# A change to a kernel

A Trainium2 kernel in raw Bass. Each change is traced through the code before it is run; then its result is given, and at the end why.

## The inputs

From the reference program:

~~~python
kernel_name = 'mk_flamingo_gated_d2_seqx_r2_a54e1a'
~~~

The reference program's inputs, by name, type and shape:

~~~text
x: float32 [8, 224, 512]
ctx_1024: float32 [8, 750, 512]
mask_BxSxS2_bf1: bool [8, 224, 750]
g_xattn: float32 [2]
g_ffn: float32 [2]
L0_xattn_Wq: float32 [512, 512]
L0_xattn_Wk: float32 [512, 512]
L0_xattn_Wv: float32 [512, 512]
L0_xattn_Wo: float32 [512, 512]
L0_ffn_w1: float32 [2048, 512]
L0_ffn_conv_w: float32 [2048, 1, 3]
L0_ffn_conv_b: float32 [2048]
L0_ffn_w2: float32 [512, 2048]
L1_xattn_Wq: float32 [512, 512]
L1_xattn_Wkv: float32 [512, 1024]
L1_xattn_Wo: float32 [512, 512]
L1_ffn_w_gate: float32 [1408, 512]
L1_ffn_w_up: float32 [1408, 512]
L1_ffn_w_down: float32 [512, 1408]
~~~

## The kernel

This version passes the check below. Parts that the changes do not touch are left out, as marked.

~~~python
from contextlib import ExitStack
import concourse.bass as bass
from concourse import mybir
F32 = mybir.dt.float32
BF16 = mybir.dt.bfloat16
I32 = mybir.dt.int32
U8 = mybir.dt.uint8
ALU = mybir.AluOpType
ACT = mybir.ActivationFunctionType
AX = mybir.AxisListType
P = 128
B, S, D, M = 8, 224, 512, 750
HALF = S // 2
KC = D // P
# ... lines 15 to 20 left out
class Chain:
    def __init__(self, eng, sem):
        self.eng, self.sem, self.base, self.k = eng, sem, 0, 0
    def link(self, ins):
        ins.then_inc(self.sem, 1)
        self.k += 1
        self.eng.wait_ge(self.sem, self.base + self.k)
    def enter_loop(self, i, per_turn):
        self.before = self.base + self.k
        self.per_turn = per_turn
        self.base, self.k = i * per_turn + self.before, 0
    def leave_loop(self, turns):
        assert self.k == self.per_turn, ("links in a turn", self.k)
        self.base, self.k = self.before + turns * self.per_turn, 0
def inverse_root(link, v, y, t):
# ... lines 36 to 39 left out
    for _ in range(3):
# ... lines 41 to 48 left out
class Item:
    def __init__(self, index, parity, last=None):
        self.index, self.parity, self.number = index, parity, last
    def __add__(self, n):
        if self.number is not None:
            return Item(self.index + n, (self.parity + n) % 2, self.number + n)
        return Item(self.index + n, (self.parity + n) % 2)
    def __eq__(self, other):
        return self.number is not None and self.number == other.number
    def exists(self):
        return self.number is None or 0 <= self.number < B
def cross_attention(nc, tag, x_in, x_out, ctx_t, weights, gate, masks, H):
    DK = D // H
    HC = H // KC
    G = HC // 2
    GROUPS = H // G
    VW = 2 * DK + 1
    scale = float(DK) ** -0.5
    stacked = DK == 32
    H2 = H // 2
    def quarter_units(q, b):
        kq = b + 1 if q < 3 else b + 2
        cc = (q + 1) % KC
        units = []
        if q == 3 and (b + 2).exists():
            units += [("X", 0, b + 2), ("X", 1, b + 2)]
        maxima = []
        if q == 2 and (b + 1).exists():
            maxima = [("M", 0, b + 1)]
        if q == 0 and b.exists() and b.number != 0 and stacked:
            maxima = [("M", 1, b)]
        chunk = [("K", (cc, 0), kq), ("K", (cc, 1), kq), ("Q", cc, kq)] if kq.exists() else []
        if q == 1 and (b + -1).exists():
            units += [("OT", 0, b + -1), ("OT", 1, b + -1)] + chunk + [("OP", 0, b + -1), ("OP", 1, b + -1)]
        else:
            units += chunk[:1] + maxima + chunk[1:] if stacked else maxima + chunk
        if (b + 1).exists():
            turn = ((0, 1, 2), (3,), (4, 5), ()) if stacked else ((0, 1), (2,), (3, 4, 5), ())
            units += [("V", j, b + 1) for j in turn[q]]
        return units
    def last_unit(q, b):
        return [("M", 1, b + 1)] if q == 3 and (b + 1).exists() and not stacked else []
    def slots_of(q, b):
        units = quarter_units(q, b)
        use = (2, 0) if len(units) <= 2 * HC else (2, 0, 1, 3)
        open_slots = sorted(4 * j + k for j in range(HC) for k in use)
        slots = [[] for _ in range(4 * HC)]
        at = [open_slots[i * len(open_slots) // len(units)] for i in range(len(units))]
        if q == 0 and not stacked and units and units[-1][0] == "V":
            at = [0, 1, 3, 6, 7][5 - len(units):]
        if units and units[0][0] == "OT" and not stacked:
            at[:2] = [0, 1]
        for slot, u in zip(at, units):
            slots[slot].append(u)
        return slots
    def prologue_steps(b):
        steps = [("X", 0, b), ("X", 1, b)]
        for cc in range(KC):
            steps += [("K", (cc, 0), b), ("K", (cc, 1), b), ("Q", cc, b)]
        for h in range(H):
            steps += [("heads", h, b)]
            steps += [("V", j, b) for j in range(NJ) if j * H // NJ == h]
            if h in (H2, H2 + 1):
                steps += [("X", h - H2, b + 1)]
            if h == H2 + 1:
                steps += [("M", 0, b)]
        return steps + [("M", 1, b), ("K", (0, 0), b + 1), ("K", (0, 1), b + 1), ("Q", 0, b + 1)]
    with ExitStack() as ctx:
        def sb(name, shape, dt):
# ... lines 118 to 125 stand in the diff
        k_tmp = sb("k_tmp", [P, 2, 2, M], BF16)
        q_tmp = sb("q_tmp", [P, 2, 2, S], BF16)
        k_st = sb("k_st", [P, 2, 16 * M], BF16)
        q_st = sb("q_st", [P, 2, 16 * S], BF16)
        v_st = sb("v_st", [P, 2, NJ, H, VW], BF16)
        p32 = sb("p32", [P, 2, NJ * S], F32)
# ... lines 132 to 134 left out
        xnT = sb("xnT", [P, 2, KC, S], BF16)
# ... lines 136 to 139 left out
        nm = sb("nm", [HALF, 2, H], F32)
        m_parts = sb("m_parts", [H2, 2, 3, S], BF16)
        o32 = sb("o32", [P, 2 if stacked else 1, 2, D], F32)
        o_lo = sb("o_lo", [P, 2, G, DK], F32)
        o_rec = sb("o_rec", [P, 2, G], F32)
        oT = sb("oT", [P, 2, KC, S], BF16)
# ... lines 146 to 149 left out
        if masks:
            ident_b = sb("ident_b", [P, P], BF16)
            carrier = sb("carrier", [P, 2], F32)
            mask8 = sb("mask8", [HALF, 2, M], U8)
            maskT8 = sb("maskT8", [MC, NJ, S], U8)
            mask_b = sb("mask_b", [HALF, 2, 2, M], BF16)
# ... lines 156 to 162 left out
        def fresh_queries(bank, k):
            t = bank.rearrange("p (c s) -> p c s", c=KC)
            return t[:, :, 0 if k == 0 else 2 * P - S:P]
        def maxima_banks(b, h, s):
            return (sm, psum[:, 0:2, :], psum[:, 2:4, :])[(2 * h + s) % 3] if b.number == 0 else sm
        w_in = [sem(f"w_in{n}") for n in range(4)]
        g_in, ctx_in, x_in_s, xres_in = sem("g_in"), sem("ctx_in"), sem("x_in"), sem("xres_in")
# ... lines 170 to 175 stand in the diff
        ctx_hi, ctx_split = sem("ctx_hi"), sem("ctx_split")
        xn_ready = sem("xn_ready")
        unit_mm, unit_hi, unit_done = sem("unit_mm"), sem("unit_hi"), sem("unit_done")
        st_ready, exp_done, phi_done, plo_done, pv_done = (
            sem("st_ready"), sem("exp_done"), sem("phi_done"), sem("plo_done"), sem("pv_done"))
        moments, roots = sem("moments"), sem("roots")
        sm_ready, sm_done, o_done = sem("sm_ready"), sem("sm_done"), sem("o_done")
# ... lines 183 to 189 stand in the diff
        class Units:
            def __init__(self, per_row=UBODY):
                self.base, self.k, self.per_row, self.start = 0, 0, per_row, 0
            def next(self):
                self.k += 1
                return self.base + self.k
            def bank(self):
                return banks[:, (self.start + self.k) % 2, :]
            def enter_loop(self, i):
                self.before = self.base + self.k
                self.base, self.k, self.start = self.before + i * (2 * self.per_row), 0, self.before
            def leave_loop(self):
                assert self.k == 2 * self.per_row, (self.k, self.per_row)
                self.base, self.k = self.before + PAIRS * 2 * self.per_row, 0
# ... lines 204 to 223 left out
        def k_stack(par, h, rows):
            return k_st[0:rows, par, h * M:(h + 1) * M]
        def q_stack(par, h, rows):
            return q_st[0:rows, par, h * S:(h + 1) * S]
# ... lines 228 to 233 left out
        block = ctx.enter_context(nc.Block())
        @block.sync
        def _(sp):
            def load_weights():
                for n in range(4):
                    stage = k_st[:, n // 2, :].bitcast(F32)[:, (n % 2) * KC * D:(n % 2 + 1) * KC * D]
                    sp.dma_start(stage.rearrange("p (c n) -> p c n", c=KC),
                                 weights[n].rearrange("(c p) n -> p c n", p=P)).then_inc(w_in[n], 16)
            sp.dma_start(g_sb[:, :], gate.partition_broadcast(P)).then_inc(g_in, 16)
            units = Units()
            def value(v):
                return v if isinstance(v, int) else sp.snap(v)
            def settle():
                sp.sem_inc(sp_steps, 1)
            def load_ctx(b, kh):
                at = 0 if b.number == 0 else value(b.index)
                if not (b.number == 0 and kh == 0):
                    sp.wait_ge(ctx_split, value(b.index * 2 + kh))
                    settle()
                sp.dma_start(c32[:, :, :], ctx_t[bass.ds(at, 1), :, :, kh * MK:(kh + 1) * MK].rearrange(
                    "o p c m -> p (o c) m")).then_inc(ctx_in, 16)
            def load_x(b):
                if b.number == 0:
                    at = 0
                else:
                    at = value(b.index)
                    sp.wait_ge(xn_ready, at)
                    settle()
                sp.dma_start(xin[:, :, :], x_in[bass.ds(at, 1), :, :, :].rearrange(
                    "o s p d -> p (o s) d")).then_inc(x_in_s, 16)
            def load_masks(b):
                if not masks:
                    return
                if b.number == 0:
                    at = 0
                else:
                    at, turned = value(b.index), value(b.index * 2)
# ... lines 271 to 276 left out
            def load_residual(b):
                at, sent = value(b.index), value(b.index * 32 + 1)
                sp.wait_ge(out_sent, sent)
                settle()
                sp.dma_start(xo[:, :, :], x_in[bass.ds(at, 1), :, :, :].rearrange(
                    "o s p d -> p (o s) d")).then_inc(xres_in, 16)
            def store(b, s, n_done):
                at, n_done = value(b.index), value(n_done)
                sp.wait_ge(unit_done, n_done)
# ... lines 286 to 302 stand in the diff
                    c0 = (0 if stacked else 8) + g * H2
                    dst = q_st[m_row + part:m_row + part + 1, b.parity, c0 * S:(c0 + H2) * S]
                    sp.dma_start(dst.rearrange("o (h s) -> o h s", h=H2),
                                 m_parts[:, g, part, :]).then_inc(m_in[g], 16)
            def after_unit(unit):
# ... lines 308 to 316 stand in the diff
                    store(b, k, n)
            def prologue(b):
                load_x(b + 1)
                load_ctx(b + 1, 0)
                for step in prologue_steps(b):
                    if step[0] == "heads":
                        if step[1] == 0:
                            load_masks(b + 1)
                        continue
                    if step == ("M", 1, b):
                        load_ctx(b + 1, 1)
                    after_unit(step)
            def quarter(q, b):
                if q == 2 and (b + 2).exists():
# ... lines 331 to 343 stand in the diff
            load_ctx(row, 0)
            load_weights()
            load_ctx(row, 1)
            load_masks(row)
            sp.wait_ge(w_hi, 4)
            sp.wait_ge(w_lo, 4)
            def enter(i):
                units.enter_loop(i)
            def leave():
                units.leave_loop()
# ... lines 354 to 356 left out
        def _(pool):
            chain = Chain(pool, pool_own)
            chain.link(nc.gpsimd.memset(ident[:, :], 0.0))
            nc.gpsimd.affine_select(out=ident[:, :], in_=ident[:, :], compare_op=ALU.not_equal, fill=1.0, base=0,
# ... lines 361 to 364 left out
            nc.gpsimd.memset(v_st[:, :, :, :, DK:DK + 1], 1.0).then_inc(preset, 1)
            def row_roots(b):
                v, y, t, half_v, eps, minus_half, three_halves = (root[:, k, :] for k in range(7))
                pool.wait_ge(moments, b.index + 1)
                if b.number != 0:
# ... lines 370 to 385 left out
            ones = k_st[m_row:m_row + 3, :, 0:16 * M] if stacked else k_st[m_row:m_row + 3, :, 8 * M:16 * M]
# ... lines 387 to 393 left out
            def quarter(q, b):
                if b.exists():
                    for h in range(q * HC, (q + 1) * HC):
                        if h == 2 * HC + HC // 2 and (b + 2).exists():
                            row_roots(b + 2)
                        hd = b.index * H + h
                        pool.wait_ge(phi_done, hd + 1)
                        if not (b.number == 0 and h < 2):
# ... lines 402 to 406 left out
        def _(act):
            units = Units()
            act.wait_ge(g_in, 16)
            nc.scalar.activation(tg[:, :], g_sb[:, :], ACT.Tanh).then_inc(gate_ready, 1)
            def split_weights():
                for n in range(4):
                    act.wait_ge(w_in[n], 16)
                    stage = k_st[:, n // 2, :].bitcast(F32)[:, (n % 2) * KC * D:(n % 2 + 1) * KC * D]
                    nc.scalar.activation(w_sb[:, n, 0, :, :].rearrange("p c n -> p (c n)"), stage,
                                         ACT.Copy).then_inc(w_hi, 1)
            def split_ctx(b, kh, after):
                if after is not None:
                    act.wait_ge(unit_mm, after)
                act.wait_ge(ctx_in, (b.index * 2 + kh + 1) * 16)
                nc.scalar.activation(chl[:, 0, :, kh * MK:(kh + 1) * MK], c32[:, :, :], ACT.Copy).then_inc(ctx_hi, 1)
            def mask_bias(b):
                if masks:
                    act.wait_ge(mask_in, (b.index + 1) * 16)
                    if b.number is None or b.number >= 2:
                        act.wait_ge(sm_done, (b.index - 1) * (2 * H))
                    nc.scalar.activation(mask_b[:, b.parity, :, :], mask8[:, :, :], ACT.Copy, scale=MASKED,
                                         bias=-MASKED).then_inc(mask_ready, 1)
            def mask_bias_t(b):
                if masks:
                    act.wait_ge(maskT_in, (b.index + 1) * 16)
                    if b.number is None or b.number >= 2:
                        act.wait_ge(st_ready, b.index * H)
                    nc.scalar.activation(maskT_b[:, b.parity, :, :], maskT8[:, :, :], ACT.Copy, scale=MASKED,
# ... lines 435 to 441 stand in the diff
                if kind == "OP":
                    return
                act.wait_ge(unit_mm, n)
                if kind == "K":
                    cc, kh = k
                    if b.number is None or b.number > 0 or cc >= 2:
                        moved = b.index + 1 if cc >= 2 else b.index
                        act.wait_ge(st_in[(cc - 2) % KC], moved * (N_ST_DMA * 16))
                    ins = nc.scalar.activation(k_tmp[:, cc % 2, 0, kh * MK:(kh + 1) * MK], bank[:, 0:MK], ACT.Copy)
                elif kind == "Q":
                    ins = nc.scalar.activation(q_tmp[:, k % 2, 0, :], bank[:, 0:S], ACT.Copy)
                elif kind == "V":
                    if k == 0 and (b.number is None or b.number >= 2):
                        act.wait_ge(pv_done, (b.index - 1) * H)
                    ins = nc.scalar.activation(v_st[0:MC, b.parity, k, :, 0:DK],
                                               bank[0:MC, :].rearrange("p (h d) -> p h d", h=H), ACT.Copy)
                elif kind == "X":
                    ins = nc.scalar.activation(xnT[:, 0, :, k * HALF:(k + 1) * HALF],
                                               bank[:, 0:KC * HALF].rearrange("p (c s) -> p c s", c=KC), ACT.Copy)
                elif kind == "M":
                    if b.number is None or b.number > 0:
                        act.wait_ge(m_in[k], b.index * 48)
                    ins = nc.scalar.activation(m_parts[:, k, 0, :], bank[0:H2, 0:S], ACT.Copy)
                else:
                    ins = nc.scalar.activation(oT[:, 0, :, k * P:min(S, (k + 1) * P)], fresh_queries(bank, k), ACT.Copy)
                ins.then_inc(unit_hi, 1)
            def exponentials(b, h):
                hd = b.index * H + h
                par = h % 2
                act.wait_ge(st_ready, H + hd + 1)
                early = b.number == 0 and h < 2
# ... lines 473 to 476 left out
            def exponentials_hi(b, h):
                hd = b.index * H + h
                par = h % 2
                act.wait_ge(exp_done, hd + 1)
                if not (b.number == 0 and h < 2):
                    act.wait_ge(pv_done, hd - 1)
                nc.scalar.activation(p_hl[0:MC, par, 0, :], p32[0:MC, par, :], ACT.Copy).then_inc(phi_done, 1)
            def prologue(b):
                split_ctx(b, 0, None)
                split_weights()
                split_ctx(b, 1, None)
                for step in prologue_steps(b):
# ... lines 489 to 491 left out
                            mask_bias_t(b)
                        continue
                    if step == ("M", 1, b):
                        split_ctx(b + 1, 0, units.k)
                    unit_hi_part(step)
# ... lines 497 to 518 stand in the diff
                    unit_hi_part(unit)
            walk(act.Fori, quarter, prologue, units.enter_loop, units.leave_loop)
        @block.vector
        def _(dve):
            own = Chain(dve, dve_own)
            link = Linker(nc, own)
            units = Units()
            his = Units(UBODY - 2)
            def split_weights():
                for n in range(4):
                    dve.wait_ge(w_hi, n + 1)
                    stage = k_st[:, n // 2, :].bitcast(F32)[:, (n % 2) * KC * D:(n % 2 + 1) * KC * D]
# ... lines 531 to 543 left out
                                                  ALU.subtract, ALU.mult)
                ins.then_inc(xn_ready, 1)
            def split_ctx(b, kh):
                cols = slice(kh * MK, (kh + 1) * MK)
                dve.wait_ge(ctx_hi, b.index * 2 + kh + 1)
                nc.vector.tensor_tensor(chl[:, 1, :, cols], c32[:, :, :], chl[:, 0, :, cols],
# ... lines 550 to 556 stand in the diff
                if kind == "OP":
                    dve.wait_ge(unit_mm, n)
                    dve.wait_ge(xres_in, (b.index + 1) * 16)
                    nc.vector.scalar_tensor_tensor(xo[:, k, :], bank[0:HALF, :], tg[0:HALF, 0:1], xo[:, k, :],
                                                   ALU.mult, ALU.add).then_inc(unit_done, 1)
                    return
                dve.wait_ge(unit_hi, his.next())
                if kind == "K":
                    cc, kh = k
                    cols = slice(kh * MK, (kh + 1) * MK)
                    ins = nc.vector.tensor_tensor(k_tmp[:, cc % 2, 1, cols], bank[:, 0:MK],
                                                  k_tmp[:, cc % 2, 0, cols], ALU.subtract)
                elif kind == "Q":
                    ins = nc.vector.tensor_tensor(q_tmp[:, k % 2, 1, :], bank[:, 0:S], q_tmp[:, k % 2, 0, :],
                                                  ALU.subtract)
                elif kind == "V":
                    ins = nc.vector.tensor_tensor(v_st[0:MC, b.parity, k, :, DK + 1:VW],
                                                  bank[0:MC, :].rearrange("p (h d) -> p h d", h=H),
                                                  v_st[0:MC, b.parity, k, :, 0:DK], ALU.subtract)
                elif kind == "X":
                    cols = slice(k * HALF, (k + 1) * HALF)
                    ins = nc.vector.tensor_tensor(xnT[:, 1, :, cols],
                                                  bank[:, 0:KC * HALF].rearrange("p (c s) -> p c s", c=KC),
                                                  xnT[:, 0, :, cols], ALU.subtract)
                elif kind == "OT":
                    cols = slice(k * P, min(S, (k + 1) * P))
                    ins = nc.vector.tensor_tensor(oT[:, 1, :, cols], fresh_queries(bank, k), oT[:, 0, :, cols],
                                                  ALU.subtract)
                elif kind == "M":
                    rest = bank[0:H2, 0:S]
                    link(nc.vector.tensor_tensor(rest, rest, m_parts[:, k, 0, :], ALU.subtract))
                    link(nc.vector.tensor_copy(m_parts[:, k, 1, :], rest))
                    ins = nc.vector.tensor_tensor(m_parts[:, k, 2, :], rest, m_parts[:, k, 1, :], ALU.subtract)
                ins.then_inc(unit_done, 1)
            def maximum(b, h, s):
                dve.wait_ge(sm_ready, (b.index * H + h) * 2 + s + 1)
                out = nm[:, s, h:h + 1]
                sm_ = maxima_banks(b, h, s)
                if masks:
                    if h == 0 and s == 0:
                        dve.wait_ge(mask_ready, b.index * 2 + 1)
                    if b.number is None:
                        nc.vector.memset(carrier[:, s:s + 1], 0.0)
                    ins = nc.vector.tensor_tensor_reduce(
                        out=sm_[0:HALF, 0:2, 0:MK], in0=sm_[0:HALF, 0:2, 0:MK],
                        in1=mask_b[:, b.parity, s, :].rearrange("p (k m) -> p k m", k=2), scale=-1.0,
# ... lines 603 to 606 left out
            def outputs(b, g):
                dve.wait_ge(pv_done, b.index * H + (g + 1) * G)
                acc = ob[:, 0:2 * G * VW].rearrange("p (s g v) -> p s g v", s=2, g=G)
                link(nc.vector.tensor_copy(o_lo[:, :, :, :], acc[:, :, :, DK + 1:VW]))
                link(nc.vector.reciprocal(o_rec[:, :, :], acc[:, :, :, DK]))
                link(nc.vector.tensor_tensor(acc[:, :, :, 0:DK], acc[:, :, :, 0:DK], o_lo[:, :, :, :], ALU.add))
                dst = o32[:, b.parity if stacked else 0, :, g * G * DK:(g + 1) * G * DK].rearrange("p s (g d) -> p s g d", g=G)
                nc.vector.tensor_tensor(dst, acc[:, :, :, 0:DK], o_rec[:, :, :].unsqueeze(3).broadcast_to(
                    [P, 2, G, DK]), ALU.mult).then_inc(o_done, 1)
            def prologue(b):
                row_moments(b)
                normalise(b)
                split_ctx(b, 0)
                split_weights()
                split_ctx(b, 1)
                dve.wait_ge(gate_ready, 1)
                for step in prologue_steps(b):
                    if step == ("K", (0, 0), b):
                        row_moments(b + 1)
                        normalise(b + 1)
                    if step[0] == "heads":
                        for s in range(2):
                            maximum(b, step[1], s)
                        continue
                    if step == ("M", 1, b):
# ... lines 632 to 645 stand in the diff
                    if (b + 1).exists():
                        maximum(b + 1, h, 0)
                    if (h - 1) % G == 0:
                        row, done = (b, h - 2) if h >= 2 else (b + -1, H - 2 + h)
                        if row.exists():
                            outputs(row, done // G)
# ... lines 652 to 662 stand in the diff
                own.enter_loop(i, 2 * LINKS)
                units.enter_loop(i)
                his.enter_loop(i)
            def leave():
                own.leave_loop(PAIRS)
                units.leave_loop()
# ... lines 669 to 672 left out
        def _(pe):
            units = Units()
            pe.sem_inc(st_ready, H)
            pe.wait_ge(preset, 2)
            pe.wait_ge(w_lo, 4)
            def project(out, w_n, w_cols, moving, m_cols, moving_is_w=False):
                for c in range(KC):
                    for n, (a, t) in enumerate(SPLIT_TERMS):
# ... lines 681 to 684 left out
                        ins = nc.tensor.matmul(out, lhs, rhs, start=(c == 0 and n == 0),
                                               stop=(c == KC - 1 and n == 2))
                return ins
            def unit_products(unit):
                kind, k, b = unit
                n = units.next()
                bank = units.bank()
                if kind in ("K", "V"):
                    kh = k[1] if kind == "K" else k * 2 // NJ
                    pe.wait_ge(ctx_split, b.index * 2 + kh + 1)
                if kind == "X" and k == 0:
                    pe.wait_ge(xn_ready, b.index + 1)
                if kind == "OT" and k == 0:
                    pe.wait_ge(o_done, (b.index + 1) * GROUPS)
                if kind == "M":
                    pe.wait_ge(sm_done, (b.index * H + (k + 1) * H2) * 2)
                if kind == "OP" and k == 0:
# ... lines 702 to 704 left out
                if kind == "K":
                    cc, kh = k
                    ins = project(bank[:, 0:MK], 1, slice(cc * P, (cc + 1) * P), chl,
                                  slice(kh * MK, (kh + 1) * MK))
                elif kind == "Q":
                    ins = project(bank[:, 0:S], 0, slice(k * P, (k + 1) * P), xnT, slice(0, S))
                elif kind == "V":
                    ins = project(bank[0:MC, :], 2, slice(0, D), chl, slice(k * MC, (k + 1) * MC), True)
                elif kind == "OP":
                    ins = project(bank[0:HALF, :], 3, slice(0, D), oT, slice(k * HALF, (k + 1) * HALF), True)
                elif kind == "M":
# ... lines 716 to 718 left out
                elif kind == "X":
                    for c in range(KC):
                        ins = nc.tensor.transpose(bank[:, c * HALF:(c + 1) * HALF], xn[:, k, c * P:(c + 1) * P],
                                                  ident[0:HALF, 0:HALF])
                else:
                    t = o32[:, b.parity if stacked else 0, :, :]
                    for c in range(KC):
# ... lines 726 to 728 left out
            def scores_t(b, h):
                hd = b.index * H + h
                if h % HC == 0:
                    pe.wait_ge(st_in[h // HC], (b.index + 1) * (N_ST_DMA * 16))
# ... lines 733 to 736 left out
                if not (b.number == 0 and h == 0):
                    pe.wait_ge(exp_done, hd)
                for j in range(NJ):
                    out = st[0:MC, j // 2, (j % 2) * S:(j % 2 + 1) * S]
                    if masks:
                        nc.tensor.matmul(out, ident_b[0:MC, 0:MC], maskT_b[:, b.parity, j, :], start=True,
                                         stop=False)
                    for t, (at, rows, _) in enumerate(terms):
                        ins = nc.tensor.matmul(out, k_stack(b.parity, at(h), rows)[:, j * MC:(j + 1) * MC],
                                               q_stack(b.parity, at(h), rows), start=(t == 0 and not masks),
                                               stop=(t == len(terms) - 1))
                ins.then_inc(st_ready, 1)
            def scores(b, h, s):
                if h % HC == 0 and s == 0:
                    pe.wait_ge(st_in[h // HC], (b.index + 1) * (N_ST_DMA * 16))
                n = (b.index * H + h) * 2 + s
                sm_ = maxima_banks(b, h, s)
                if b.number != 0:
# ... lines 755 to 757 left out
                for t, (at, _, rows) in enumerate(terms):
                    for kh in range(2):
                        ins = nc.tensor.matmul(sm_[0:HALF, kh, 0:MK],
                                               q_stack(b.parity, at(h), rows)[:, s * HALF:(s + 1) * HALF],
                                               k_stack(b.parity, at(h), rows)[:, kh * MK:(kh + 1) * MK],
                                               start=(t == 0), stop=(t == len(terms) - 1))
                ins.then_inc(sm_ready, 1)
            def values(b, h):
                hd = b.index * H + h
                pe.wait_ge(phi_done, hd + 1)
                pe.wait_ge(plo_done, hd + 1)
                if h % G == 0 and not (b.number == 0 and h == 0):
                    pe.wait_ge(o_done, b.index * GROUPS + h // G)
                for s in range(2):
                    c0 = (s * G + h % G) * VW
                    for j in range(NJ):
                        for part, width in ((0, VW), (1, DK + 1)):
                            ins = nc.tensor.matmul(
                                ob[:, c0:c0 + width],
                                p_hl[0:MC, h % 2, part, j * S + Q0[s]:j * S + Q0[s] + P],
                                v_st[0:MC, b.parity, j, h, 0:width], start=(j == 0 and part == 0),
                                stop=(j == NJ - 1 and part == 1))
# ... lines 780 to 788 left out
            def quarter(q, b):
                slots = slots_of(q, b)
                for j in range(HC):
                    h = q * HC + j
                    for unit in slots[4 * j]:
                        unit_products(unit)
                    if b.exists():
                        scores_t(b, h)
                    for unit in slots[4 * j + 1]:
                        unit_products(unit)
                    if (b + 1).exists():
                        scores(b + 1, h, 0)
                    if h < 2 and (b + -1).exists():
                        values(b + -1, H - 2 + h)
                    elif h >= 2 and b.exists():
                        values(b, h - 2)
                    for unit in slots[4 * j + 2]:
                        unit_products(unit)
                    if (b + 1).exists():
                        scores(b + 1, h, 1)
                    for unit in slots[4 * j + 3]:
                        unit_products(unit)
# ... lines 811 to 816 stand in the diff
    F = w1T.shape[1]
    FC = F // P
    GC = 2
    NG = FC // GC
    RING = 4
    W = F * D // P
    with ExitStack() as ctx:
        def sb(name, shape, dt):
            return ctx.enter_context(nc.sbuf_tensor(f"{tag}_{name}", shape, dt))
        def pb(name, shape, dt=F32):
            return ctx.enter_context(nc.psum_tensor(f"{tag}_{name}", shape, dt))
        def sem(name):
            return ctx.enter_context(nc.semaphore(f"{tag}_{name}"))
        w32 = sb("w32", [P, 2, W], F32)
        w1q = sb("w1q", [P, KC, F], BF16)
# ... lines 832 to 857 left out
        xqT = sb("xqT", [P, KC, S], BF16)
# ... lines 859 to 876 left out
        w_in = [[sem(f"w_in{n}_{q}") for q in range(4)] for n in range(2)]
        small_in, x_in_s, xres_in, out_sent = sem("small_in"), sem("x_in"), sem("xres_in"), sem("out_sent")
# ... lines 879 to 890 left out
        QH = FC // 2
# ... lines 892 to 910 left out
        block = ctx.enter_context(nc.Block())
        @block.sync
        def _(sp):
            sp.dma_start(xin[:, :, :], x_in[0:1, :, :, :].rearrange("o s p d -> p (o s) d")).then_inc(x_in_s, 16)
            sp.dma_start(cw[:, :, :], conv_w).then_inc(small_in, 16)
            sp.dma_start(cb[:, :], conv_b).then_inc(small_in, 16)
            sp.dma_start(g_sb[:, :], gate.partition_broadcast(P)).then_inc(small_in, 16)
            for n, w, c in ((0, w1T, KC), (1, w2T, FC)):
# ... lines 919 to 924 left out
            def turn(b, par):
                if in_range(b + 1):
                    sp.wait_ge(xn_ready, b + 1)
                    sp.sem_inc(sp_steps, 1)
                    sp.dma_start(xin[:, :, :], x_in[bass.ds(b + 1, 1), :, :, :].rearrange(
# ... lines 930 to 934 left out
                sp.dma_start(xres[:, :, :], x_in[bass.ds(b - 1, 1), :, :, :].rearrange(
                    "o s p d -> p (o s) d")).then_inc(xres_in, 16)
                for s in range(2):
                    sp.wait_ge(y_ready, (b - 1) * 2 + s + 2)
                    sp.sem_inc(sp_steps, 1)
                    sp.dma_start(x_out[bass.ds(b - 1, 1), s:s + 1, :, :].rearrange("o s p d -> p (o s d)"),
                                 xo[:, s, :]).then_inc(out_sent, 16)
            turns(sp.Fori, turn)
            sp.wait_ge(out_sent, B * 2 * 16 + 1)
        @block.gpsimd
        def _(pool):
            nc.gpsimd.memset(ones[:, :], 1.0).then_inc(preset, 1)
            pool.wait_ge(preset, 1)
            nc.gpsimd.memset(ident[:, :], 0.0).then_inc(preset, 1)
            pool.wait_ge(preset, 2)
            nc.gpsimd.affine_select(out=ident[:, :], in_=ident[:, :], compare_op=ALU.not_equal, fill=1.0, base=0,
                                    pattern=[[-1, P]], channel_multiplier=1).then_inc(preset, 1)
            pool.wait_ge(preset, 3)
            nc.gpsimd.tensor_copy(ident_b[:, :], ident[:, :]).then_inc(preset, 1)
# ... lines 954 to 959 left out
            def turn(b, par):
                if in_range(b - 1):
                    pool.wait_ge(sB_ready, b)
                    for q in range(2):
                        part = h[:, 1 - par, q * QH:(q + 1) * QH, :]
                        nc.gpsimd.tensor_tensor(part, part, sB[:, :].unsqueeze(1).broadcast_to([P, QH, S]),
# ... lines 966 to 968 left out
        def _(act):
# ... lines 970 to 978 left out
            def prepare(b):
                act.wait_ge(xT_ready, b + 1)
                for s in range(2):
                    nc.scalar.activation(xqT[:, :, s * HALF:(s + 1) * HALF],
                                         xT_ps[:, s * 512:s * 512 + KC * HALF].rearrange("p (c s) -> p c s", c=KC),
# ... lines 984 to 1011 left out
        def _(dve):
# ... lines 1013 to 1098 left out
            def round_hidden(b, par, q):
                dve.wait_ge(h_scaled, b * 2 + q + 1)
                part = slice(q * QH, (q + 1) * QH)
# ... lines 1102 to 1143 left out
        def _(pe):
# ... lines 1145 to 1239 left out
def fp4_ffn(nc, tag, x_in, x_out, w_gate, w_up, w_down, gate):
# ... lines 1241 to 1243 left out
    GROUPS = [(0, 512), (512, 512), (1024, F - 1024)]
    TR = [(0, 4), (4, 4), (8, 3)]
    NG = len(GROUPS)
    x_in = x_in.rearrange("b s p d -> (b s p) d").rearrange("(t p) d -> t p d", p=P)
    x_out = x_out.rearrange("b s p d -> (b s p) d").rearrange("(t p) d -> t p d", p=P)
    with ExitStack() as ctx:
        def sb(name, shape, dt):
            return ctx.enter_context(nc.sbuf_tensor(f"{tag}_{name}", shape, dt))
        def pb(name, shape, dt=F32):
            return ctx.enter_context(nc.psum_tensor(f"{tag}_{name}", shape, dt))
        def sem(name):
            return ctx.enter_context(nc.semaphore(f"{tag}_{name}"))
# ... lines 1256 to 1291 left out
        g_in, x_in_s, xres_in, out_sent = sem("g_in"), sem("x_in"), sem("xres_in"), sem("out_sent")
# ... lines 1293 to 1309 left out
        def weight_blocks(n):
            c, cols = piece(n)[1]
            view = staged(n, w32).rearrange("p (c n) -> p c n", c=c)
            f0, m = TR[n % NG]
            if n < 2 * NG:
                return [([view[:, f, k * P:(k + 1) * P] for f in range(m)],
                         lambda part, k=k: gu[:, n // NG, part, k, f0 * P:(f0 + m) * P]) for k in range(KC)]
            return [([view[:, k, f * P:(f + 1) * P] for k in range(KC)],
                     lambda part, f=f: wd[:, part, f0 + f, :]) for f in range(m)]
# ... lines 1319 to 1342 left out
        def _(sp):
            for n in range(NP):
# ... lines 1345 to 1348 left out
                if n == 0:
                    sp.dma_start(g_sb[:, :], gate.partition_broadcast(P)).then_inc(g_in, 16)
                    sp.dma_start(xin[:, :], x_in[0, :, :]).then_inc(x_in_s, 16)
            for t in (1, 2):
                sp.wait_ge(xn_ready, t)
                sp.dma_start(xin[:, :], x_in[t, :, :]).then_inc(x_in_s, 16)
# ... lines 1355 to 1373 left out
        def _(pool):
# ... lines 1375 to 1410 left out
        def _(act):
# ... lines 1412 to 1429 left out
            def h_hi(t, g):
                act.wait_ge(tb_mm, h_use(t + 1, g))
                f0, m = TR[g]
# ... lines 1433 to 1448 left out
        def _(dve):
# ... lines 1450 to 1489 left out
            def make_h(t, par, g):
                c0, w = GROUPS[g]
# ... lines 1492 to 1503 left out
            def h_lo(t, g):
                f0, m = TR[g]
# ... lines 1506 to 1550 left out
        def _(pe):
            pe.wait_ge(preset, 2)
            k = 0
            for n in range(NP):
                pe.wait_ge(w_quant, n + 1)
                for src, _ in weight_blocks(n):
# ... lines 1557 to 1563 left out
            def x_transpose(t):
# ... lines 1565 to 1567 left out
                for c in range(KC):
                    ins = nc.tensor.transpose(tb[:, c * P:(c + 1) * P], xq[:, c * P:(c + 1) * P], ident[:, :])
                ins.then_inc(tb_mm, 1)
            def gate_up(t, g):
# ... lines 1572 to 1575 left out
                c0, w = GROUPS[g]
                for n, bank in enumerate((gp, up)):
                    for k in range(KC):
                        for j, (a, b) in enumerate(SPLIT_TERMS):
                            ins = nc.tensor.matmul(bank[:, g, 0:w], xqT[:, a, k, :], gu[:, n, b, k, c0:c0 + w],
                                                   start=(k == 0 and j == 0), stop=(k == KC - 1 and j == 2))
                ins.then_inc(gu_ready, 1)
            def h_transpose(t, par, g):
# ... lines 1584 to 1586 left out
                f0, m = TR[g]
                for c in range(m):
                    ins = nc.tensor.transpose(tb[:, c * P:(c + 1) * P], hq[:, par, (f0 + c) * P:(f0 + c + 1) * P],
# ... lines 1590 to 1608 left out
            for g in range(NG):
                gate_up(0, g)
            x_transpose(1)
            turns(pe.Fori, turn)
FFN1_LINKS = 27
def program(nc, x, ctx_t, mask, mask_t, g_xattn, g_ffn, Wq0T, Wk0T, Wv0T, Wo0T, w1T, conv_w, conv_b, w2T,
            Wq1, Wkv1, Wo1, w_gate, w_up, w_down, out):
    x1, x2, x3 = (nc.dram_tensor(f"x{n}", (B, 2, HALF, D), F32, kind="Internal").ap() for n in (1, 2, 3))
    cross_attention(nc, "a0", x, x1, ctx_t, (Wq0T, Wk0T, Wv0T, Wo0T), g_xattn[0:1], None, 16)
    bit_ffn(nc, "f0", x1, x2, w1T, conv_w, conv_b, w2T, g_ffn[0:1])
    cross_attention(nc, "a1", x2, x3, ctx_t, (Wq1, Wkv1[:, 0:D], Wkv1[:, D:2 * D], Wo1), g_xattn[1:2],
                    (mask, mask_t), 8)
    fp4_ffn(nc, "f1", x3, out, w_gate, w_up, w_down, g_ffn[1:2])
def kernel(x, ctx_1024, mask_BxSxS2_bf1, g_xattn, g_ffn, L0_xattn_Wq, L0_xattn_Wk, L0_xattn_Wv, L0_xattn_Wo,
           L0_ffn_w1, L0_ffn_conv_w, L0_ffn_conv_b, L0_ffn_w2, L1_xattn_Wq, L1_xattn_Wkv, L1_xattn_Wo,
           L1_ffn_w_gate, L1_ffn_w_up, L1_ffn_w_down):
    import numpy as np
    import concourse.bacc as bacc
    from concourse.bass_utils import run_bass_kernel_spmd
    lay = np.ascontiguousarray
    mask = np.asarray(mask_BxSxS2_bf1).view(np.uint8)
    arrays = {
        "x": lay(np.asarray(x).reshape(B, 2, HALF, D)),
        "ctx_t": lay(np.asarray(ctx_1024).reshape(B, M, KC, P).transpose(0, 3, 2, 1)),
        "mask": lay(mask),
        "mask_t": lay(mask.transpose(0, 2, 1)),
        "g_xattn": lay(g_xattn),
        "g_ffn": lay(g_ffn),
        "Wq0T": lay(np.asarray(L0_xattn_Wq).T),
        "Wk0T": lay(np.asarray(L0_xattn_Wk).T),
        "Wv0T": lay(np.asarray(L0_xattn_Wv).T),
        "Wo0T": lay(np.asarray(L0_xattn_Wo).T),
        "w1T": lay(np.asarray(L0_ffn_w1).T),
        "conv_w": lay(np.asarray(L0_ffn_conv_w).reshape(-1, P, 3).transpose(1, 0, 2)),
        "conv_b": lay(np.asarray(L0_ffn_conv_b).reshape(-1, P).T),
        "w2T": lay(np.asarray(L0_ffn_w2).T),
# ... lines 1645 to 1652 left out
    args = [nc.dram_tensor(f"in_{k}", a.shape, mybir.dt.from_np(a.dtype), kind="ExternalInput").ap()
            for k, a in arrays.items()]
    out = nc.dram_tensor("out", (B, 2, HALF, D), F32, kind="ExternalOutput").ap()
# ... lines 1656 to 1658 left out
~~~

## The check

Each version is built for the chip and then run in the instruction-level simulator with its race detector on. The run must end, and the outputs must be finite and agree with the reference within bounds. A version can fail by a data race, a semaphore race, a deadlock, NaN or inf, wrong values, a read of memory that it has not written, or a refusal by the build. The simulator fills memory that was never written with NaN and refuses most reads of bytes that still belong to an earlier tile. The race detector takes semaphore waits and drains, with what follows from them, as order. Queue order serves between TensorE's matmuls and transposes, except in the row-tile case below; on another engine it does not order a compute instruction's write after an earlier compute instruction's read, whatever the distance. It also counts as data races, when nothing orders them, two engines on one PSUM bank and 32-partition quadrant, reads included; two matmuls from different row tiles of one tiling mode into one bank and quadrant; and two Pool instructions in which different Q7 cores both read or both write the same 16 partitions, the cores being counted from each operand's start partition. A wait on an engine's compute instruction covers its earlier compute instructions. Most reads of SBUF or PSUM bytes last written under another tensor's name are refused, padding included.

## Change 1, to the kernel above

~~~diff
--- before.py
+++ after.py
@@ -118,8 +118,12 @@
             return ctx.enter_context(nc.sbuf_tensor(f"{tag}_{name}", shape, dt))
         def pb(name, shape):
             return ctx.enter_context(nc.psum_tensor(f"{tag}_{name}", shape, F32))
+        sems = []
         def sem(name):
-            return ctx.enter_context(nc.semaphore(f"{tag}_{name}"))
+            sems.append(nc.alloc_semaphore(f"{tag}_{name}"))
+            return sems[-1]
+        q_dram = nc.dram_tensor(f"{tag}_q", (KC, 2, P, S), BF16, kind="Internal").ap()
+        k_dram = nc.dram_tensor(f"{tag}_k", (KC, 2, P, M), BF16, kind="Internal").ap()
         w_sb = sb("w", [P, 4, 2, KC, D], BF16)
         c32 = sb("c32", [P, KC, MK], F32)
         chl = sb("chl", [P, 2, KC, M], BF16)
@@ -170,6 +174,7 @@
         st_in = [sem(f"st_in{c}") for c in range(KC)]
         m_in = [sem(f"m_in{g}") for g in range(2)]
         out_sent = sem("out_sent")
+        k_sent, q_sent = sem("k_sent"), sem("q_sent")
         sp_steps = sem("sp_steps")
         preset = sem("preset")
         w_hi, w_lo, gate_ready = sem("w_hi"), sem("w_lo"), sem("gate_ready")
@@ -183,7 +188,7 @@
         dve_own, pool_own = sem("dve_own"), sem("pool_own")
         if masks:
             mask_in, maskT_in, mask_ready = sem("mask_in"), sem("maskT_in"), sem("mask_ready")
-        N_ST_DMA = 6 * HC
+        N_ST_DMA = 6
         mid = Item(3, 1)
         UBODY = sum(len(quarter_units(q, b) + last_unit(q, b)) for q, b in ((2, mid), (3, mid), (0, mid + 1), (1, mid + 1)))
         PAIRS = (B - 2) // 2
@@ -286,17 +291,20 @@
                 settle()
                 sp.dma_start(x_out[bass.ds(at, 1), s:s + 1, :, :].rearrange(
                     "o s p d -> p (o s d)"), xo[:, s, :]).then_inc(out_sent, 16)
-            def regroup(b, cc, n_done, stack, tmp, width, parts):
+            def regroup(b, cc, n_done, sent, tmp, dram, stack, width, parts):
                 sp.wait_ge(unit_done, n_done)
+                sp.dma_start(dram[cc].rearrange("a p n -> p a n"), tmp[:, cc % 2, :, :]).then_inc(sent, 16)
+                n_used = value((b.index - 1) * H + (cc + 1) * HC)
+                n_sent = value((b.index * KC + cc + 1) * 16)
                 if b.number is None or b.number >= 2:
-                    n_used = value((b.index - 1) * H + (cc + 1) * HC)
                     settle()
                     sp.wait_ge(st_ready, n_used)
+                sp.wait_ge(sent, n_sent)
                 for (row, col), part in zip(((0, 0), (32, 0), (64, 0)) if stacked else ((0, 0), (64, 0), (0, 8)), parts):
-                    for h in range(HC):
-                        c0 = col + cc * HC + h
-                        sp.dma_start(stack[row:row + DK, b.parity, c0 * width:(c0 + 1) * width],
-                                     tmp[h * DK:(h + 1) * DK, cc % 2, part, :]).then_inc(st_in[cc], 16)
+                    c0 = col + cc * HC
+                    sp.dma_start(stack[row:row + DK, b.parity, c0 * width:(c0 + HC) * width].rearrange(
+                        "p (h n) -> p h n", h=HC), dram[cc, part].rearrange(
+                        "(h p) n -> p h n", h=HC)).then_inc(st_in[cc], 16)
             def move_maxima(b, g, n_done):
                 sp.wait_ge(unit_done, n_done)
                 for part in range(3):
@@ -308,9 +316,9 @@
                 kind, k, b = unit
                 n = units.next()
                 if kind == "K" and k[1] == 1:
-                    regroup(b, k[0], value(n), k_st, k_tmp, M, (0, 1, 0))
+                    regroup(b, k[0], value(n), k_sent, k_tmp, k_dram, k_st, M, (0, 1, 0))
                 elif kind == "Q":
-                    regroup(b, k, value(n), q_st, q_tmp, S, (0, 0, 1))
+                    regroup(b, k, value(n), q_sent, q_tmp, q_dram, q_st, S, (0, 0, 1))
                 elif kind == "M":
                     move_maxima(b, k, n)
                 elif kind == "OP":
@@ -331,13 +339,12 @@
                     load_x(b + 2)
                     load_ctx(b + 2, 0)
                     load_masks(b + 2)
-                if q == 3:
-                    if (b + 2).exists():
-                        load_ctx(b + 2, 1)
                 if q == 0 and (b + -1).exists():
                     load_residual(b + -1)
                 for unit in quarter_units(q, b) + last_unit(q, b):
                     after_unit(unit)
+                    if unit[:2] == ("Q", KC - 1) and (b + 2).exists():
+                        load_ctx(b + 2, 1)
             sp.sem_inc(out_sent, 1)
             row = Item(0, 0, 0)
             load_x(row)
@@ -435,7 +442,7 @@
                                          bias=-MASKED).then_inc(mask_ready, 1)
             def unit_hi_part(unit):
                 kind, k, b = unit
-                if unit[:2] == ("K", (0, 0)) and b.number != 0:
+                if unit[:2] == ("K", (0, 0)) and b.number == 1:
                     split_ctx(b, 1, None)
                 n = units.next()
                 bank = units.bank()
@@ -497,22 +504,26 @@
                 mask_bias(b + 1)
             def quarter(q, b):
                 if q == 3 and (b + 2).exists():
-                    split_ctx(b + 2, 0, units.base + units.k)
+                    split_ctx(b + 2, 1, units.base + units.k)
                 if q == 1 and (b + 1).exists():
                     mask_bias_t(b + 1)
                 slots = slots_of(q, b)
+                def unit_step(unit):
+                    unit_hi_part(unit)
+                    if unit[:2] == ("K", (KC - 1, 1)) and (b + 2).exists():
+                        split_ctx(b + 2, 0, None)
                 for j in range(HC):
                     for unit in slots[4 * j]:
-                        unit_hi_part(unit)
+                        unit_step(unit)
                     if b.exists():
                         exponentials(b, q * HC + j)
                     for unit in slots[4 * j + 1]:
-                        unit_hi_part(unit)
+                        unit_step(unit)
                     if b.exists():
                         exponentials_hi(b, q * HC + j)
                     for k in (2, 3):
                         for unit in slots[4 * j + k]:
-                            unit_hi_part(unit)
+                            unit_step(unit)
                 if q == 3 and (b + 2).exists():
                     mask_bias(b + 2)
                 for unit in last_unit(q, b):
@@ -550,7 +561,7 @@
                                         ALU.subtract).then_inc(ctx_split, 1)
             def unit_lo_part(unit):
                 kind, k, b = unit
-                if unit[:2] == ("K", (0, 0)) and b.number != 0:
+                if unit[:2] == ("K", (0, 0)) and b.number == 1:
                     split_ctx(b, 1)
                 n = units.next()
                 bank = units.bank()
@@ -632,14 +643,18 @@
                         split_ctx(b + 1, 0)
                     unit_lo_part(step)
             def quarter(q, b):
-                if q == 3 and (b + 2).exists():
-                    split_ctx(b + 2, 0)
                 slots = slots_of(q, b)
+                def unit_step(unit):
+                    unit_lo_part(unit)
+                    if unit[:2] == ("K", (KC - 1, 1)) and (b + 2).exists():
+                        split_ctx(b + 2, 0)
                 for j in range(HC):
                     h = q * HC + j
+                    if q == 3 and j == 1 and (b + 2).exists():
+                        split_ctx(b + 2, 1)
                     for k in (0, 1):
                         for unit in slots[4 * j + k]:
-                            unit_lo_part(unit)
+                            unit_step(unit)
                     preparing = q == 2 and (b + 2).exists()
                     if preparing and j == HC - 1:
                         normalise(b + 2)
@@ -652,11 +667,11 @@
                     if preparing and j == (HC - 2) // 2:
                         row_moments(b + 2)
                     for unit in slots[4 * j + 2]:
-                        unit_lo_part(unit)
+                        unit_step(unit)
                     if (b + 1).exists():
                         maximum(b + 1, h, 1)
                     for unit in slots[4 * j + 3]:
-                        unit_lo_part(unit)
+                        unit_step(unit)
                 for unit in last_unit(q, b):
                     unit_lo_part(unit)
             def enter(i):
@@ -811,6 +826,7 @@
                 for unit in last_unit(q, b):
                     unit_products(unit)
             walk(pe.Fori, quarter, prologue, units.enter_loop, units.leave_loop)
+    nc.clear_and_free_semaphores(sems)
 LINKS_PER_ROW = 44 - 14
 ROUND = 1.5 * 2.0 ** 23
 def bit_ffn(nc, tag, x_in, x_out, w1T, conv_w, conv_b, w2T, gate):
~~~

### Trace

1. Diff inventory, in order.
   - `sem` now calls `nc.alloc_semaphore` and collects into `sems`. New DRAM tensors `q_dram` (KC,2,P,S) and `k_dram` (KC,2,P,M), both BF16.
   - New semaphores `k_sent`, `q_sent`. `N_ST_DMA` goes from 6*HC to 6.
   - `regroup` sends tmp to DRAM, waits, then issues three DMAs from DRAM into the stack. Its two callers pass the new arguments.
   - SP: `load_ctx(b + 2, 1)` moves from the start of q 3 to after unit ("Q", 3), which is in q 2.
   - ACT: the second-half split at K(0,0) stays only for row 1. Half 0 is split after K(3,1), half 1 at the start of q 3.
   - DVE: the same, with half 1 at `q == 3 and j == 1`.
   - `nc.clear_and_free_semaphores(sems)` after the `with` block.

2. Shapes. `tmp[:, cc % 2, :, :]` is [128, 2, n] and `dram[cc]` rearranged "a p n -> p a n" is [128, 2, n]. For H = 16, HC = 4 and DK = 32: `dram[cc, part]` as "(h p) n -> p h n" is [32, 4, n], and the stack slice is [32, 4, n]. For H = 8 both are [64, 2, n]. Source row h*DK+p goes to partition row+p, head column c0+h, as the old per-head copy did. The SBUF side takes partitions from dim 0 only. Both sides are BF16, so SP needs no cast. Names differ by `tag`, so a0 and a1 do not clash.

3. Are the DRAM bytes written before they are read? K(cc,0) and K(cc,1) fill columns 0 to 2*MK = 750 of both parts of k_tmp. Q fills S columns in both parts. `wait_ge(unit_done, n_done)` covers the DVE low part, and ACT's high part through `unit_hi`. The whole [128, 2, n] block is sent, then `sp.wait_ge(sent, n_sent)` holds the reads.

4. Count of `sent`. Per tensor the order is row 0 cc 0,1,2,3, row 1 cc 0 (prologue), then row 1 cc 1,2,3 in q 0,1,2 of row 0, then row 2 cc 0 in q 3. n_sent for row 0 cc 0 is 16, row 1 cc 0 is (4+0+1)*16 = 80, row 7 cc 3 is 512. Each equals all increments so far, and SP waits before sending the next, so one DMA is in flight per semaphore. Each wait has one meaning.

5. `st_in[cc]`: 3 K DMAs plus 3 Q DMAs, times 16, make 96 per row, which matches `N_ST_DMA * 16`. The remaining literal is `m_in`, 48 per row, untouched.

6. Can ACT overwrite k_tmp while the DRAM send reads it? K of row b, cc 2 waits `st_in[0] >= (b+1)*96`. Those stack DMAs were issued after SP's wait on `sent`, so their completion implies the send ended. For cc 0 with b > 0 it waits `st_in[2] >= b*96`. The same wait covers q_tmp, since the 96 includes the Q DMAs. The order holds.

7. Can row b+1's send overwrite `dram[cc]` while row b's stack DMAs read it? Row b+1 cc = q+1 is projected in quarter q of row b. PE ran `scores(b, h)` for that chunk in quarter q+1 of row b-1, with `pe.wait_ge(st_in[h // HC], (b.index + 1) * 96)`. From there unit_mm, unit_hi, unit_done lead to SP. For cc 0 of row b+2, in q 3 of b, PE had waited for row b+1's chunk 0 in q 0 of b. Row 1 cc 0 in the prologue follows the row 0 head scores. Ordered. The parity WAR on the stack keeps its `st_ready` wait: row 2 cc 0 waits n_used = H + HC, i.e. row 0's first HC heads after the initial increment of H.

8. c32 loads. In q 2 of b, SP runs `load_ctx(b + 2, 0)` waiting `ctx_split >= (b+2)*2`, that is, both halves of b+1. For b = 0 this is 4: row 0 gives 2, the prologue split of row 1 half 0 gives 3, and half 1 at K(0,0) with `b.number == 1` gives 4. After Q 3, `load_ctx(b + 2, 1)` waits for 5; DVE gives it after K(3,1), which comes before Q 3. DVE's split follows ACT's through `ctx_hi`, so both readers of c32 are done.

9. `split_ctx(b + 2, 0, None)` has no unit_mm wait of its own: does PE still read chl half 0? Its readers for row b+1 are K(cc,0) and V with j*2//6 = 0, so j 0 to 2. Stacked V 0 to 2 are in q 0; unstacked V 0,1 in q 0 and V 2 in q 1. K(3,0) precedes K(3,1), and `unit_hi_part` of K(3,1) has waited `unit_mm` for it. A wait on PE's instruction covers its earlier ones. V 3 to 5 read half 1 only. Closed by `act.wait_ge(unit_mm, n)`; DVE inherits it.

10. Half 1 at q 3: ACT waits unit_mm up to `units.base + units.k`, all units through q 2, which includes K(3,1) and V 5. DVE then waits `ctx_hi`, so its write to `chl[:, 1]` is ordered as well.

11. Could DVE's half 1 split at j == 1 come too late, PE needing it at j = 0? Stacked q 3 has X0, X1, K00, K01, Q0 on open slots 0,2,...,14: indices 0,1,3,4,6 give slots 0,2,6,8,12. K00 needs `ctx_split >= (b+2)*2+1` (already given), and K01 at slot 8 needs +2. DVE gives it before slot 4. Unstacked: open slots 0 to 7, at = 0,1,3,4,6. K00 is in slot 3 (half 0 suffices), K01 in slot 4. DVE's split stands at the start of j = 1, before its own K01. This is the narrowest place, and it holds with one slot boundary.

12. Cycle through SP? ACT at q 3 needs ctx_in of half 1. SP needs unit_done of Q 3, st_ready at b*H + H (row b-1's heads, done), its own DRAM send, and ctx_split half 0. All come from q 2 or before. ACT's half 0 split in q 2 needs only the load at the start of q 2. No engine waits on a later item of its own chain.

13. Tail. q 2 of row 5 splits row 7 half 0, q 3 of row 5 half 1. For row 6, `(b + 2).exists()` is false on SP, ACT and DVE. Inside the loop `number` is None: `b.number == 1` is false and `exists()` true, matching on all three. Final ctx_split is 16 and ctx_in 256. The splits do not use the Chain, so link counts stay.

14. Registers and waits on SP: `n_used` for row 0 is a negative integer at cc 0 but is never waited on. The `st_ready` and `sent` waits stand back to back, as `w_hi` and `w_lo` do.

15. Clearing. The call stands outside the `with`, so the Block has been left. `sent`, `st_in` and `ctx_in` are all waited on at full count. `sp_steps` has no waiter and no DMA behind it. Whether the clear itself is fenced against the next layer's use of the numbers lies in the builder, on which the Trainium skill does not say; nothing printed shows a pending increment.

16. Weighing: no fault follows from the printed lines. The riskiest new access is ACT's overwrite of chl half 0 after K(3,1), closed by the unit_mm wait inside `unit_hi_part`. Next is the DVE split at j == 1, closed by K01 falling in slot 8 or 4. The residual risk is the bulk semaphore clear. The forecast is a pass.

Verdict before the run: it passes the check (chance of passing: 82 in 100).

### Result

The version failed with a semaphore race.

~~~text
SemaphoreRace: SP (I-7520) increments semaphore 109:f0_x_in from 0 to 16 but is not ordered after Pool (I-7516), which cleared it: on hardware the increment may land before that and be discarded.
~~~

## Trying a fix

The message names SP's instruction I-7520, which takes semaphore 109, now called f0_x_in, from 0 to 16, and Pool's I-7516, which cleared that number. The added `nc.clear_and_free_semaphores(sems)` gives the numbers of a0 back, and `bit_ffn` takes them again. Its SP block opens with the load of `xin` that adds 16 to `x_in_s`, with no wait in front. Nothing orders SP behind Pool's clear, so the clear may erase the 16. Step 15 left this open. A repair can make every engine wait for the clear. One all-engine barrier directly after it serves all reused semaphores and both layer calls; a wait in front of one DMA would hold only SP. The clear is printed at no other place.

~~~diff
--- before.py
+++ after.py
@@ -828,4 +828,5 @@
             walk(pe.Fori, quarter, prologue, units.enter_loop, units.leave_loop)
     nc.clear_and_free_semaphores(sems)
+    nc.all_engine_barrier()
 LINKS_PER_ROW = 44 - 14
 ROUND = 1.5 * 2.0 ** 23
~~~

Pool reaches the barrier after its clear, and no engine starts the next layer before the barrier ends, so the increment from 0 to 16 follows the clear. The barrier stands outside the loops and the block and changes no count, tile or chain link. The remaining risk is a fault that the first one hid in the second attention layer, with 8 heads, or a clear that itself comes too early. The steps on the data movement find none, so a pass is likely. Chance of passing: 88 in 100.

The patched version passed the check.

The run confirms that, with the barrier behind the clear, both attention layers and both FFN layers pass; the patched version was not run on a chip. It cures the fault at both calls of `cross_attention` and keeps the whole change. It gives up any overlap of the next layer's first instructions with the clear, on all engines. That `f1` needs the barrier after a1 was not run alone. No other printed place needs mending.

## Why change 1 failed

The deciding rule comes from the message: an increment must be ordered after the clear, or it may be discarded. Leaving a0's Block orders only what came before the clear. Before the change `sem` entered each semaphore in the `ExitStack`, and no explicit clear stood between the layers.

A chip could be harmed. The Trainium skill's architecture page says that engines run their own streams and synchronise only through semaphores. A clear late enough to fall after some or all of the 16 would wipe them, and a wait for 16 that runs after the clear would not end. How often the timing allows that is not run.

The trace in hindsight. Step 15 went wrong. It says "nothing printed shows a pending increment" and leaves the fence to "the builder". It raised the next layer's use of the numbers but did not trace it: it checked only backwards, at a0's increments, and step 16 forecast a pass with the clear as residual risk. The question was what follows the clear, and `program` shows in print that `bit_ffn` does. The call was new in kind at that point and deserved its own trace.

The counts of 96 per row, the final 16 and 256, and the slots in step 11 recount correctly.

To carry over. When a change clears and frees semaphores between two phases, look at each engine's first increments of, and waits on, the reused semaphores in the next phase, and find what puts them after the clear, such as a wait, a barrier or a block end (a wait that runs before the clear can be met by an old count); having all old increments done is only half of the check.
